# A change to a kernel

A Trainium2 kernel in Tile. Each change is traced through the code before it is run; then its result is given, and at the end why.

## The inputs

From the reference program:

~~~python
kernel_name = 'mk_macaron_d2_jaxref_r8_8c9dd1'
~~~

The reference program's inputs, by name, type and shape:

~~~text
L0_attn_x: float32 [4, 512, 128]
L0_attn_W_qkv: float32 [128, 3072]
L0_attn_RF: float32 [16, 64, 64]
L0_attn_W_out: float32 [1024, 128]
L0_attn_b_out: float32 [128]
L0_ffn_w_gate: float32 [16, 128]
L0_ffn_w1_e: float32 [16, 64, 128]
L0_ffn_w3_e: float32 [16, 64, 128]
L0_ffn_w2_e: float32 [16, 128, 64]
L0_ffn_w1_s: float32 [128, 128]
L0_ffn_w3_s: float32 [128, 128]
L0_ffn_w2_s: float32 [128, 128]
L1_attn_w_qkv: float32 [128, 3072]
L1_attn_w_o: float32 [1024, 128]
L1_attn_log_p: float32 [16, 1, 1]
L1_attn_log_a: float32 [16, 1, 1]
L1_attn_w1: float32 [32, 32]
L1_attn_b1: float32 [32]
L1_attn_w2: float32 [32, 16]
L1_attn_b2: float32 [16]
L1_ffn_Wg: float32 [128, 512]
L1_ffn_bg: float32 [512]
L1_ffn_Wu: float32 [128, 512]
L1_ffn_bu: float32 [512]
L1_ffn_Wd: float32 [512, 128]
L1_ffn_bd: float32 [128]
L1_ffn_Wq: float32 [128, 512]
L1_ffn_keys: float32 [4, 64, 2, 64]
L1_ffn_down_embed: float32 [512, 128]
L1_ffn_up_embed: float32 [512, 128]
~~~

## The kernel

This version passes the check below. Parts that the changes do not touch are left out, as marked.

~~~python
from contextlib import ExitStack
import numpy as np
import concourse.bass as bass
import concourse.tile as tile
from concourse import mybir
from concourse._compat import with_exitstack
from concourse.masks import make_identity
FP = mybir.dt.float32
AF = mybir.ActivationFunctionType
ALU = mybir.AluOpType
AX = mybir.AxisListType
PSUM = bass.MemoryType.PSUM
DRAM = bass.MemoryType.DRAM
P = 128
NB, SEQ, DIM = 4, 512, 128
NT = NB * SEQ // P
BT = SEQ // P
H, DH = 16, 64
NHP = H // 2
EPS_LN = 1e-5
NE, FE = 16, 64
NG = 4
NCH = NE * FE // P
PH, NK, TK, NX = 4, 64, 8, 512
NXC = NX // P
NEAR, NFAR = TK * NK, TK * TK
ALL = NEAR + NFAR
GQ = 8
XTOP = SEQ - GQ
RW = 640
KW = XTOP + P
GW = XTOP + 20
TW = XTOP + 72
ORDERED = {getattr(mybir.EngineType, e) for e in ("PE", "DVE", "Activation", "Pool")}
MASKED = -1.0e30
LOWEST = -3.0e38
TAKEN = -2.9e38
def bc(ap, axis, n):
    shape = list(ap.shape)
    shape.insert(axis, n)
    return ap.unsqueeze(axis).to_broadcast(shape)
# ... lines 42 to 47 stand in the diff
        nc = self.nc
        const = ctx.enter_context(tc.tile_pool(name="const", bufs=1, reuse_waits="tile"))
        self.const = const
        self.xs, self.pinned = [], False
        self.tokens()
        self.ident = const.tile([P, P], FP, tag="ident", name="ident")
        make_identity(nc, self.ident)
        self.nhalf = const.tile([P, BT], FP, tag="nhalf", name="nhalf")
        nc.vector.memset(self.nhalf, -0.5)
    def tokens(self):
        x_tok = self.t["x"].flatten_outer_dims()
        for i in range(NT):
# ... lines 60 to 63 left out
    def load(self, pool, name, shape, src, eng=None):
        w = pool.tile(shape, FP, tag=name, name=name)
        ins = (eng or self.nc.sync).dma_start(w, src)
        if self.pinned:
            self.tc.keep_in_program_order(ins)
        return w
# ... lines 70 to 74 left out
    def norm_T(self, blk, sb, ps, ps_tag, keep=None):
# ... lines 76 to 88 left out
    def norm_T_apply(self, blk, sb, ps, ps_tag, stats, keep=None, bufs=2):
        nc = self.nc
        mv, rs = stats
        pt = ps.tile([P, SEQ], FP, tag=ps_tag, name="ln_pt")
        for i in range(BT):
            if keep is None:
                xn = sb.tile([P, DIM], FP, tag="ln_xn", name="ln_xn")
            else:
                xn = keep[:, i, :DIM]
# ... lines 98 to 101 left out
        xT = sb.tile([P, SEQ], FP, tag="ln_xT", name="ln_xT", bufs=bufs)
        nc.scalar.copy(xT, pt)
        return xT
    def norm_stats(self, i, sb):
        nc = self.nc
        st = sb.tile([P, 6], FP, tag="lt_st", name="lt_st")
        mv = sb.tile([P, 2], FP, tag="lt_mv", name="lt_mv")
        nc.vector.bn_stats(st, self.xs[i])
        nc.vector.bn_aggr(mv, st)
        rs = sb.tile([P, 1], FP, tag="lt_rs", name="lt_rs")
        nc.gpsimd.tensor_scalar(rs, mv[:, 1:2], EPS_LN, None, ALU.add)
        nc.gpsimd.tensor_tensor(rs, rs, self.nhalf[:, 0:1], ALU.pow)
        return mv, rs
    def norm_apply(self, i, sb, stats):
        mv, rs = stats
# ... lines 117 to 126 stand in the diff
        nc = self.nc
        d = sd.tile([NE, SEQ], FP, tag="rows", name="rows")
        for a, rows in parts:
            nc.sync.dma_start(d[rows, :], a)
        w = sb.tile([P, NE // 2, SEQ], FP, tag="spread", name="spread")
        for o in range(2):
            at = d[o::2, :]
            at = bass.AP(at.tensor, at.offset, [[0, DH], *at.ap])
            nc.sync.dma_start(w[o * DH : (o + 1) * DH], at)
        return w
    def residual(self, i, psum, scale):
        self.nc.vector.scalar_tensor_tensor(self.xs[i], psum, scale, self.xs[i], ALU.mult, ALU.add)
# ... lines 139 to 147 left out
    def moe(self, between=None):
        nc, tc = self.nc, self.tc
        with (
            tc.tile_pool(name="m_sb", bufs=2, reuse_waits="tile") as sb,
            tc.tile_pool(name="m_d", bufs=2, space=DRAM) as sd,
            tc.tile_pool(name="m_ps", bufs=5, space=PSUM, reuse_waits="tile") as ps,
            tc.tile_pool(name="m_ps1", bufs=1, space=PSUM, reuse_waits="tile") as ps1,
            tc.tile_pool(name="m_po", bufs=2, space=PSUM, reuse_waits="tile") as pso,
        ):
            def gate(blk):
                xT = self.norm_T(blk, sb, ps, "mm")
                pl = ps1.tile([P, BT, NE], FP, tag="gate", name="pl")
# ... lines 160 to 209 left out
                ws = sb.tile([P, BT], FP, tag="ws", name="ws")
# ... lines 211 to 214 left out
                pc = ps1.tile([NE, SEQ], FP, tag="gate", name="pcT")
                for i in range(BT):
                    nc.tensor.transpose(pc[:, i * P : (i + 1) * P], w[:, i, :], self.ident)
                cT = sb.tile([NE, SEQ], FP, tag="cT", name="cT")
# ... lines 219 to 221 left out
                hT = sb.tile([P, NCH + 1, SEQ], FP, tag="hT", name="hT")
                for c in range(NCH + 1):
                    pg = ps.tile([P, SEQ], FP, tag="mm", name="pg")
                    nc.tensor.matmul(pg, self.w1[:, c * P : (c + 1) * P], xT, start=True, stop=True)
                    pu = ps.tile([P, SEQ], FP, tag="mm", name="pu")
# ... lines 227 to 235 left out
                    po = pso.tile([P, DIM], FP, tag="po", name="po")
# ... lines 237 to 261 left out
    def linear_fold(self, pool):
        nc, tc = self.nc, self.tc
        self.wf = wf = pool.tile([P, 2, H * DH], FP, tag="wf", name="wf")
# ... lines 265 to 268 left out
        with tc.tile_pool(name="af_ps", bufs=4, space=PSUM, reuse_waits="tile") as ps:
# ... lines 270 to 290 left out
    def linear_attn(self):
        nc, tc, wf = self.nc, self.tc, self.wf
        with (
            tc.tile_pool(name="a_w", bufs=1, reuse_waits="tile") as wp,
            tc.tile_pool(name="a_sb", bufs=2, reuse_waits="tile") as sb,
            tc.tile_pool(name="a_d", bufs=2, space=DRAM) as sd,
            tc.tile_pool(name="a_ps", bufs=5, space=PSUM, reuse_waits="tile") as ps,
            tc.tile_pool(name="a_po", bufs=3, space=PSUM, reuse_waits="tile") as pso,
# ... lines 299 to 305 left out
                xn = sb.tile([P, BT, DIM + 1], FP, tag="xn", name="xn")
# ... lines 307 to 315 left out
                        pk = ps.tile([P, SEQ], FP, tag="mm", name="pk")
# ... lines 317 to 325 left out
                    pq = ps.tile([P, SEQ], FP, tag="mm", name="pq")
# ... lines 327 to 334 left out
                    pu = pso.tile([P, n, DIM + 1], FP, tag="po", name="pu")
# ... lines 336 to 353 left out
                pd = pso.tile([P, SEQ], FP, tag="po", name="pd")
# ... lines 355 to 379 left out
                    pt = ps.tile([P, 4, P], FP, tag="mm", name="pt")
# ... lines 381 to 383 left out
                    pm = ps.tile([P, 4, DIM], FP, tag="mm", name="pm")
# ... lines 385 to 400 left out
                    py = pso.tile([P, DIM], FP, tag="po", name="py")
# ... lines 402 to 414 left out
    def peer_weights(self, pool, soon):
        t, nc = self.t, self.nc
        D = NX
        self.wg = self.load(pool, "wg", [P, D], t["Wg"])
        self.wu = self.load(pool, "wu", [P, D], t["Wu"])
        self.wd = self.load(pool, "wd", [P, D // P, DIM], t["Wd"].rearrange("(c p) o -> p c o", p=P))
        self.bg = self.load(pool, "bg", [P, D // P], t["bg"])
        self.bu = self.load(pool, "bu", [P, D // P], t["bu"])
        self.bd = self.load(pool, "bd", [P, DIM], t["bd"].partition_broadcast(P))
        nc.gpsimd.tensor_scalar(self.bd, self.bd, 0.5, None, ALU.mult)
        self.downT = self.load(pool, "downT", [P, NX], t["downT"])
        self.up = self.load(pool, "up", [P, NXC, DIM], t["up"].rearrange("(c p) o -> p c o", p=P))
        self.wsim = pool.tile([P, 2 * PH * NK], FP, tag="wsim", name="wsim")
        self.wqT = self.load(soon, "wqT", [P, PH, DIM], t["WqT"].rearrange("(c p) i -> p c i", p=P))
        self.kT = self.load(soon, "keysT", [P, PH, NK], t["keysT"])
    def peer_fold(self):
        nc, tc = self.nc, self.tc
        with tc.tile_pool(name="pf_ps", bufs=1, space=PSUM, reuse_waits="tile") as ps:
            for odd in range(2):
                r = slice(odd * NK, (odd + 1) * NK)
                pm = ps.tile([P, PH, NK], FP, tag=f"pm{odd}", name="pm")
                for k in range(PH):
                    nc.tensor.matmul(
                        pm[:, k, :], self.wqT[r, k, :], self.kT[r, k, :], start=True, stop=True
# ... lines 439 to 452 stand in the diff
                    u.stats = self.norm_T_stats(blk, sb)
                def norm(u):
                    u.xT = self.norm_T_apply(u.blk, sb, ps, "mm", u.stats, bufs=1)
                    u.hT = sb.tile([P, NXC, SEQ], FP, tag="hT", name="hT")
                    u.sP = sb.tile([P, NXC, SEQ], FP, tag="sP", name="sP")
                def quarter(u, c):
                    pq = ps.tile([P, 2 * PH * NK], FP, tag="mm", name="psim")
                    nc.tensor.matmul(
                        pq, u.xT[:, c * P : (c + 1) * P], self.wsim, start=True, stop=True
                    )
                    sim = sb.tile([P, 2, PH, NK], FP, tag="sim", name="sim", bufs=4)
                    nc.scalar.copy(sim.rearrange("p a h k -> p (a h k)"), pq)
                    u.sims.append(sim)
                    cols = slice(c * P, (c + 1) * P)
                    pg = ps.tile([P, SEQ], FP, tag="mm", name="pg")
                    nc.tensor.matmul(pg, self.wg[:, cols], u.xT, start=True, stop=True)
                    pd = ps.tile([P, SEQ], FP, tag="mm", name="pd")
                    nc.tensor.matmul(pd, self.downT[:, cols], u.xT, start=True, stop=True)
                    pu = ps.tile([P, SEQ], FP, tag="mm", name="pu")
                    nc.tensor.matmul(pu, self.wu[:, cols], u.xT, start=True, stop=True)
                    g = sb.tile([P, SEQ], FP, tag="g", name="g")
                    nc.scalar.activation(g, pg, AF.Silu, bias=self.bg[:, c : c + 1])
                    nc.scalar.activation(u.sP[:, c, :], pd, AF.Silu)
# ... lines 476 to 593 stand in the diff
                e.turn()
                d.select()
                f.norm(i - 2)
                d.heads()
                f.scores(i - 3, 0)
                e.weigh()
                e.finish()
                f.copies(i - 3, 0)
                f.turned(i - 2)
                b.take(0)
                f.scores(i - 3, 1)
                f.copies(i - 3, 1)
# ... lines 606 to 612 stand in the diff
                if 0 < blk < NB:
                    blocks[blk].quarter(part)
                f.scores(i - 3, 2)
                f.copies(i - 3, 2)
                nc.scalar.preload_act_table_set("natural_log_exp_and_others")
                b.norm8()
# ... lines 619 to 623 left out
                if part == 1 and 0 < blk + 1 < NB:
# ... lines 625 to 628 left out
    def attn_weights(self, pool, first):
# ... lines 630 to 637 left out
        for q in range(4):
            at = slice(q * H2, (q + 1) * H2)
# ... lines 640 to 686 left out
        self.near = keep.tile([4, H, TW], FP, tag="near", name="near")
        for q in range(4):
            nc.sync.dma_start(self.near[q], rows1[:, 3 - q : 3 - q + TW])
    def peer_and_scores(self, sd):
        nc, tc = self.nc, self.tc
        with (
            tc.tile_pool(name="q_1", bufs=1, reuse_waits="tile") as s1,
            tc.tile_pool(name="q_sb", bufs=2, reuse_waits="tile") as sb,
            tc.tile_pool(name="q_s", bufs=4, reuse_waits="tile") as ss,
            tc.tile_pool(name="q_ps2", bufs=2, space=PSUM, reuse_waits="tile") as ps2,
        ):
            kT = {}
            class Tile:
                def __init__(u, n):
                    u.n, (u.b, u.ib) = n, divmod(n, BT)
                    u.J = (u.ib + 1) * P
                    u.stats = self.norm_stats(n, sb)
                def norm(u):
                    u.xn = self.norm_apply(u.n, sb, u.stats)
                def turned(u, ps):
                    u.xT = self.norm_turn(u.xn, sb, ps)
# ... lines 708 to 718 left out
                        p = ps.tile([P, 2, 2, P], FP, tag="mm", name="p")
# ... lines 720 to 742 left out
                        pv = ps.tile([P, SEQ], FP, tag="mm", name="pv")
# ... lines 744 to 773 left out
            class Then:
                def __init__(u, ps):
                    u.ps = ps
                def stats(u, n):
                    if 0 <= n < NT:
                        self.tiles.append(Tile(n))
                def norm(u, n):
                    if 0 <= n < NT:
                        self.tiles[n].norm()
                def turned(u, n):
                    if 0 <= n < NT:
                        self.tiles[n].turned(u.ps)
                def rotate(u, n, s):
                    if 0 <= n < NT:
                        self.tiles[n].rotate(s, u.ps)
                def rotated(u, n, s):
                    if 0 <= n < NT:
                        self.tiles[n].rotated(s)
                def scores(u, n, t):
                    if 0 <= n < NT:
                        self.tiles[n].scores(t)
                def copies(u, n, t):
                    if 0 <= n < NT:
                        self.tiles[n].copies(t)
                def values_in(u, n):
# ... lines 799 to 811 stand in the diff
            tc.manual_schedule(engines=ORDERED),
        ):
            vs = {}
            class Pair:
                def __init__(u, unit, g0):
                    u.unit, u.t, u.g0, u.n = unit, unit.t, g0, (4, 2, 1, 1)[unit.t.ib]
                    g1 = g0 + 2 * u.n - 1
                    u.gs = [g1 - k for k in range(2 * u.n)]
                    u.q0 = unit.q0 + g1 * GQ
                    u.J = u.t.ib * P + u.q0 + GQ
# ... lines 822 to 830 stand in the diff
                            bass.AP(
                                x.tensor, x.offset, [[SEQ, 4 * H], [-4 * H * SEQ, m], [1, J]]
                            ),
                        )
# ... lines 835 to 841 stand in the diff
                    ):
                        kind = int(step > 0)
                        pitch = (SEQ, TW)[kind]
                        nc.sync.dma_start(
                            G[kind::2, :, :J],
                            bass.AP(x.tensor, x.offset, [[pitch, 4 * H], [step, m], [1, J]]),
                        )
                    u.G = [G.rearrange("p (n s) w -> p s n w", s=4)[:, s, :, :J] for s in range(4)]
                def load(u):
                    J, m = u.J, 2 * u.n
                    u.F = sf.tile([P, m, SEQ // u.n], FP, tag="F", name="F")
                    for half in range(2):
                        x = u.t.S[u.q0 + 4 * half : u.q0 + 4 * half + 4]
                        nc.sync.dma_start(
                            u.F[half::2, :, :J],
                            bass.AP(
                                x.tensor, x.offset, [[SEQ, 4 * H], [-GQ * H * SEQ, m], [1, J]]
                            ),
                        )
                def masks(u):
                    J = u.J
                    base = self.kz[:, u.off : u.off + J]
                    win = bass.AP(base.tensor, base.offset, [base.ap[0], [GQ, 2 * u.n], [1, J]])
                    nc.gpsimd.tensor_tensor(u.F[:, :, :J], u.F[:, :, :J], win, ALU.add)
                    if J < u.t.J:
                        nc.gpsimd.memset(u.F[:, :, J : u.t.J], 0.0)
                def mix1(u, busy):
                    J, n, u.busy = u.J, u.n, busy
                    ph = psh.tile([P, 4, n, SEQ // n], FP, tag="four", name="ph")
                    for x in range(4):
                        for r in range(4):
                            at = slice(32 * r, 32 * (r + 1))
                            nc.tensor.matmul(
                                ph[32 * x : 32 * (x + 1), r, :, :J],
                                self.w1s[at],
                                u.G[x ^ 1][at],
                                start=True,
# ... lines 879 to 885 stand in the diff
                        x = ht
                    nc.scalar.activation(ht, x, AF.Gelu, bias=self.b1)
                def mix2(u):
                    J = u.J
                    pf = [ps.tile([P, u.n, SEQ // u.n], FP, tag="one", name="pf") for _ in range(2)]
                    for r in range(4):
                        for c in range(2):
                            at = slice(c * DH, (c + 1) * DH)
                            nc.tensor.matmul(
                                pf[c][32 * r : 32 * (r + 1), :, :J],
                                self.w2b[at].rearrange("p h a -> p (h a)"),
                                u.ht[at, r, :, :J],
# ... lines 898 to 914 left out
                def exps(u):
                    mn, sm = u.unit.mn, u.unit.sm
                    for k, g in enumerate(u.gs):
                        F = u.F[:, k, : u.J]
                        nc.scalar.activation(
                            F,
                            F,
                            AF.Exp,
                            bias=mn[:, g : g + 1],
                            scale=-1.0,
                            accum_out=sm[:, g : g + 1],
                        )
                def turn(u):
                    nj, m = u.t.ib + 1, 2 * u.n
                    if not u.g0:
                        wT = s1.tile([P, BT * H * DH], FP, tag="wT", name="wT")
                        u.unit.wT = wT[:, : nj * H * u.unit.nq].rearrange(
                            "p (j h q) -> p j h q", j=nj, h=H
                        )
                    w, j1 = min(m, 4), 4 // min(m, 4)
                    for j0 in range(0, nj, j1):
                        js = range(j0, min(j0 + j1, nj))
                        for s0 in range(0, m, w):
                            pt = ps.tile([P, SEQ], FP, tag="one", name="pt")
                            for j in js:
                                for s in range(w):
                                    at = ((j - j0) * w + s) * P
                                    nc.tensor.transpose(
                                        pt[:, at : at + P],
                                        u.F[:, m - 1 - s0 - s, j * P : (j + 1) * P],
                                        self.ident,
                                    )
                            q = (u.g0 + s0) * GQ
                            nc.vector.tensor_copy(
                                u.unit.wT[:, js.start : js.stop, :, q : q + w * GQ].rearrange(
                                    "p j h (r q) -> p j h r q", q=2
                                ),
                                pt[:, : len(js) * w * P].rearrange(
                                    "p (j r h q) -> p j h r q", j=len(js), h=H, q=2
                                ),
                            )
            class Unit:
                def __init__(u, t, q0):
                    u.t, u.q0, u.nq = t, q0, P if t.ib < 2 else P // 2
                    u.ng = u.nq // GQ
# ... lines 960 to 966 stand in the diff
                    nc.vector.reciprocal(u.sm, u.sm)
                def norms(u):
                    pn = ps.tile([u.ng, P], FP, tag="one", name="pn")
                    nc.tensor.transpose(pn, u.sm, self.ident)
                    sT = sb.tile([u.ng, H, 2, 4], FP, tag="sT", name="sT")
                    nc.vector.tensor_copy(sT, pn.rearrange("g (r h q) -> g h q r", h=H, q=2))
                    d = sd.tile([H, u.nq], FP, tag="sd", name="sd")
# ... lines 974 to 976 left out
                    u.rn = sb.tile([P, NHP, u.nq], FP, tag="rn", name="rn")
                    for o in range(2):
                        at = d[o::2, :]
                        at = bass.AP(at.tensor, at.offset, [[0, DH], *at.ap])
                        nc.sync.dma_start(u.rn[o * DH : (o + 1) * DH], at)
# ... lines 982 to 988 stand in the diff
                            for j in range(nj):
                                for o in range(2):
                                    h = 2 * c + o
                                    nc.tensor.matmul(
                                        po[o * DH : (o + 1) * DH, c, :],
                                        vs[u.t.n - u.t.ib + j][:, h * DH : (h + 1) * DH],
# ... lines 995 to 998 left out
                        to, rn = [
                            v.rearrange("p c (g q r) -> p c g q r", q=2, r=4)
                            for v in (u.t.aT[:, :, u.q0 + x : u.q0 + x + nq], u.rn[:, :, x : x + nq])
                        ]
                        po = po.rearrange("p c (g r q) -> p c g q r", q=2, r=4)
                        nc.vector.tensor_tensor(to, po, rn, ALU.mult)
            def project(t):
                py = ps.tile([P, DIM], FP, tag="one", name="py")
                for c in range(NHP):
                    nc.tensor.matmul(
                        py,
                        t.aT[:, c, :],
                        self.awo[:, c, :],
                        start=(c == 0),
# ... lines 1013 to 1049 stand in the diff
                    if p is p.unit.parts[-1]:
                        n = max(k + 1, p.unit.end + 5)
# ... lines 1052 to 1073 stand in the diff
    n = Net(ctx, tc, t)
    aw = ctx.enter_context(tc.tile_pool(name="aw", bufs=1, reuse_waits="tile"))
    pw = ctx.enter_context(tc.tile_pool(name="pw", bufs=1, reuse_waits="tile"))
    nd = ctx.enter_context(tc.tile_pool(name="nd", bufs=1, space=DRAM))
    projections = ExitStack()
    qw = projections.enter_context(
        tc.tile_pool(name="qw", bufs=1, side="right", reuse_waits="tile")
    )
    with tc.tile_pool(name="mw", bufs=1, reuse_waits="tile") as mw:
        n.moe_weights(mw)
        with (
            tc.tile_pool(name="lw", bufs=1, reuse_waits="tile") as lw,
            tc.tile_pool(name="k_sb", bufs=1, reuse_waits="tile") as ks,
            tc.tile_pool(name="k_d", bufs=1, space=DRAM) as kd,
        ):
            def between(ps):
# ... lines 1090 to 1092 left out
                n.peer_weights(pw, mw)
# ... lines 1094 to 1096 left out
            n.linear_fold(mw)
        n.peer_fold()
        n.linear_attn()
        n.moe()
# ... lines 1101 to 1111 stand in the diff
    ang = np.outer(np.arange(SEQ, dtype=f), inv).astype(f).T
    return np.concatenate([np.cos(ang)] * 4), np.concatenate([np.sin(ang)] * 4)
def laid_out(i):
    def cat(*a):
# ... lines 1116 to 1118 left out
    a["w1T"] = cat(i["L0_ffn_w1_e"].reshape(NE * FE, DIM).T, i["L0_ffn_w1_s"].T)
    a["w3T"] = cat(i["L0_ffn_w3_e"].reshape(NE * FE, DIM).T, i["L0_ffn_w3_s"].T)
    a["w2T"] = np.concatenate(
        [i["L0_ffn_w2_e"].transpose(0, 2, 1).reshape(NE * FE, DIM), i["L0_ffn_w2_s"].T]
# ... lines 1123 to 1134 left out
    keys = i["L1_ffn_keys"].transpose(2, 0, 3, 1).reshape(PH, 2, NK, NK)
# ... lines 1136 to 1162 left out
~~~

## The check

Each version is built for the chip and then run in the instruction-level simulator with its race detector on. The run must end, and the outputs must be finite and agree with the reference within bounds. A version can fail by a data race, a semaphore race, a deadlock, NaN or inf, wrong values, a read of memory that it has not written, or a refusal by the build. The simulator fills memory that was never written with NaN and refuses most reads of bytes that still belong to an earlier tile. Tile gives a tile its slot at its first write; tiles of one tag take their slots in the order in which the code first writes them, while other ready work may be reordered; a deadlock over slots is found when the kernel is built. The race detector takes semaphore waits and drains, with what follows from them, as order. Queue order serves between TensorE's matmuls and transposes, except in the row-tile case below; on another engine it does not order a compute instruction's write after an earlier compute instruction's read, whatever the distance. It also counts as data races, when nothing orders them, two engines on one PSUM bank and 32-partition quadrant, reads included; two matmuls from different row tiles of one tiling mode into one bank and quadrant; and two Pool instructions in which different Q7 cores both read or both write the same 16 partitions, the cores being counted from each operand's start partition. A wait on an engine's compute instruction covers its earlier compute instructions. Most reads of SBUF or PSUM bytes last written under another tensor's name are refused, padding included.

## Change 1, to the kernel above

~~~diff
--- before.py
+++ after.py
@@ -42,6 +42,122 @@
 def rows(q):
     a = q % 4 * 2 * H + q // 4
     return slice(a, a + 2 * H - 1, 2)
+class Route:
+    def __init__(u, net, i, sb, ps, tag, spare=False):
+        u.net, u.nc, u.i, u.sb, u.ps, u.tag, u.spare = net, net.nc, i, sb, ps, tag, spare
+    def best(u):
+        nc, sb = u.nc, u.sb
+        u.top8 = sb.tile([P, 2, PH, TK], FP, tag="best", name="best")
+        for h in range(PH):
+            nc.vector.max(u.top8[:, 1, h, :], u.sim[:, 1, h, :])
+            nc.vector.max(u.top8[:, 0, h, :], u.sim[:, 0, h, TK:])
+    def near(u):
+        nc, sb = u.nc, u.sb
+        u.al = sb.tile([P, PH, NEAR + 2 * NFAR], FP, tag="al", name="al")
+        for h in range(PH):
+            nc.gpsimd.tensor_tensor(
+                u.al[:, h, :NEAR].rearrange("p (i j) -> p i j", j=NK),
+                bc(u.sim[:, 0, h, :TK], 2, NK),
+                bc(u.sim[:, 1, h], 1, TK),
+                ALU.add,
+            )
+    def far(u):
+        nc = u.nc
+        for k, x in enumerate((u.top8[:, 0], u.sim[:, 0, :, :TK])):
+            at = NEAR + k * NFAR
+            nc.gpsimd.tensor_tensor(
+                u.al[:, :, at : at + NFAR].rearrange("p h (i j) -> p h i j", j=TK),
+                bc(x, 3, TK),
+                bc(u.top8[:, 1], 2, TK),
+                ALU.add,
+            )
+    def tops(u, *heads):
+        if not heads[0]:
+            u.top = u.sb.tile([P, PH, TK], FP, tag="top", name="top")
+        for h in heads:
+            u.nc.vector.max(u.top[:, h, :], u.al[:, h, NEAR:])
+        if heads[-1] == PH - 1:
+            u.least = u.sb.tile([P, PH], FP, tag="least", name="least")
+            u.nc.vector.tensor_scalar(u.least, u.top[:, :, 0], -1.0, None, ALU.mult)
+    def replace(u, *heads):
+        if not heads[0]:
+            u.rep = u.sb.tile([P, PH, ALL], FP, tag="rep", name="rep", bufs=1 if u.spare else 2)
+        for h in heads:
+            u.nc.vector.match_replace(
+                u.rep[:, h, :], u.top[:, h, :], u.al[:, h, :ALL], LOWEST
+            )
+    def take(u, half):
+        for h in (2 * half, 2 * half + 1):
+            u.tops(h)
+            u.replace(h)
+    def norm8(u):
+        nc, sb = u.nc, u.sb
+        ex = sb.tile([P, PH, TK], FP, tag="ex", name="ex")
+        u.z = sb.tile([P, PH], FP, tag="z", name="z")
+        for h in range(PH):
+            nc.scalar.activation(
+                ex[:, h, :],
+                u.top[:, h, :],
+                AF.Exp,
+                bias=u.least[:, h : h + 1],
+                accum_out=u.z[:, h : h + 1],
+            )
+        nc.scalar.activation(u.z, u.z, AF.Ln)
+    def shift(u):
+        nc = u.nc
+        nc.vector.tensor_tensor(u.z, u.least, u.z, ALU.subtract)
+    def exps(u):
+        nc = u.nc
+        if u.spare:
+            u.wt = u.al[:, :, :ALL]
+        else:
+            u.wt = u.sb.tile([P, PH, ALL], FP, tag="wt", name="wt")
+        for h in range(PH):
+            nc.scalar.activation(
+                u.wt[:, h, :], u.al[:, h, :ALL], AF.Exp, bias=u.z[:, h : h + 1]
+            )
+    def select(u):
+        u.nc.vector.scalar_tensor_tensor(u.wt, u.rep, TAKEN, u.wt, ALU.is_lt, ALU.mult)
+    def heads(u):
+        nc, sb = u.nc, u.sb
+        nc.gpsimd.tensor_tensor(u.wt[:, 0:2], u.wt[:, 0:2], u.wt[:, 2:4], ALU.add)
+        u.ws = sb.tile([P, ALL + 1], FP, tag="ws", name="ws", bufs=1 if u.spare else 2)
+        nc.gpsimd.tensor_tensor(u.ws[:, :ALL], u.wt[:, 0], u.wt[:, 1], ALU.add)
+        x = u.net.xs[u.i]
+        nc.gpsimd.tensor_tensor(x, x, u.net.bd, ALU.add)
+    def last(u):
+        nc = u.nc
+        ws = u.ws
+        nc.vector.tensor_reduce(
+            ws[:, ALL : ALL + 1], ws[:, NEAR - 1 : ALL], AX.X, ALU.add
+        )
+        nc.vector.tensor_copy(ws[:, NEAR - 1 : NEAR], ws[:, ALL : ALL + 1])
+    def turn(u):
+        nc, ps = u.nc, u.ps
+        u.pw = ps.tile([P, NXC, P], FP, tag=u.tag, name="pw")
+        for c in range(NXC):
+            nc.tensor.transpose(u.pw[:, c, :], u.ws[:, c * P : (c + 1) * P], u.net.ident)
+        u.po = ps.tile([P, DIM], FP, tag=u.tag, name="po")
+        for c in range(NXC):
+            nc.tensor.matmul(
+                u.po,
+                u.hT[:, c, :],
+                u.net.wd[:, c, :],
+                start=(c == 0),
+                stop=False,
+            )
+    def weigh(u):
+        nc, sb = u.nc, u.sb
+        u.cT = sb.tile([P, NXC, P], FP, tag="cT", name="cT", bufs=1 if u.spare else 2)
+        nc.vector.tensor_tensor(u.cT, u.pw, u.sP, ALU.mult)
+    def finish(u):
+        nc = u.nc
+        for c in range(NXC):
+            nc.tensor.matmul(
+                u.po, u.cT[:, c, :], u.net.up[:, c, :], start=False, stop=(c == NXC - 1)
+            )
+    def add(u):
+        u.net.residual(u.i, u.po, 0.5)
 class Net:
     def __init__(self, ctx, tc, t):
         self.tc, self.nc, self.t = tc, tc.nc, t
@@ -117,10 +233,10 @@
         xn = sb.tile([P, DIM], FP, tag="lt_xn", name="lt_xn")
         self.nc.vector.tensor_scalar(xn, self.xs[i], mv[:, 0:1], rs, ALU.subtract, ALU.mult)
         return xn
-    def norm_turn(self, xn, sb, ps):
-        pt = ps.tile([P, P], FP, tag="mm", name="lt_pt")
+    def norm_turn(self, xn, sb, ps, tag="mm", bufs=2):
+        pt = ps.tile([P, P], FP, tag=tag, name="lt_pt")
         self.nc.tensor.transpose(pt, xn, self.ident)
-        xT = sb.tile([P, P], FP, tag="lt_xT", name="lt_xT")
+        xT = sb.tile([P, P], FP, tag="lt_xT", name="lt_xT", bufs=bufs)
         self.nc.scalar.copy(xT, pt)
         return xT
     def spread(self, sb, sd, parts):
@@ -439,14 +555,14 @@
                     )
                 dst = self.wsim.rearrange("p (k o n) -> p k o n", o=2, n=NK)
                 nc.vector.tensor_copy(dst[:, :, odd, :], pm)
-    def peer(self, then=None):
+    def peer(self, then):
         nc, tc = self.nc, self.tc
         with (
             tc.tile_pool(name="p_sb", bufs=2, reuse_waits="tile") as sb,
-            tc.tile_pool(name="p_ps", bufs=4 if then else 8, space=PSUM, reuse_waits="tile") as ps,
+            tc.tile_pool(name="p_ps", bufs=4, space=PSUM, reuse_waits="tile") as ps,
             tc.manual_schedule(engines=ORDERED),
         ):
-            blocks, state = {}, {}
+            blocks = {}
             class Block:
                 def __init__(u, blk):
                     u.blk, u.sims = blk, []
@@ -476,118 +592,22 @@
                     nc.vector.scalar_tensor_tensor(
                         u.hT[:, c, :], pu, self.bu[:, c : c + 1], g, ALU.add, ALU.mult
                     )
-            class Route:
-                def __init__(u, i):
-                    u.i, (u.blk, u.k) = i, divmod(i, BT)
-                    u.sim = blocks[u.blk].sims[u.k]
-                def best(u):
-                    u.top8 = sb.tile([P, 2, PH, TK], FP, tag="best", name="best")
-                    for h in range(PH):
-                        nc.vector.max(u.top8[:, 1, h, :], u.sim[:, 1, h, :])
-                        nc.vector.max(u.top8[:, 0, h, :], u.sim[:, 0, h, TK:])
-                def sums(u):
-                    u.al = sb.tile([P, PH, NEAR + 2 * NFAR], FP, tag="al", name="al")
-                    for h in range(PH):
-                        nc.gpsimd.tensor_tensor(
-                            u.al[:, h, :NEAR].rearrange("p (i j) -> p i j", j=NK),
-                            bc(u.sim[:, 0, h, :TK], 2, NK),
-                            bc(u.sim[:, 1, h], 1, TK),
-                            ALU.add,
-                        )
-                    for k, x in enumerate((u.top8[:, 0], u.sim[:, 0, :, :TK])):
-                        at = NEAR + k * NFAR
-                        nc.gpsimd.tensor_tensor(
-                            u.al[:, :, at : at + NFAR].rearrange("p h (i j) -> p h i j", j=TK),
-                            bc(x, 3, TK),
-                            bc(u.top8[:, 1], 2, TK),
-                            ALU.add,
-                        )
-                def take(u, half):
-                    if not half:
-                        u.top = sb.tile([P, PH, TK], FP, tag="top", name="top")
-                        u.rep = sb.tile([P, PH, ALL], FP, tag="rep", name="rep")
-                    for h in (2 * half, 2 * half + 1):
-                        nc.vector.max(u.top[:, h, :], u.al[:, h, NEAR:])
-                        nc.vector.match_replace(
-                            u.rep[:, h, :], u.top[:, h, :], u.al[:, h, :ALL], LOWEST
-                        )
-                    if half:
-                        u.least = sb.tile([P, PH], FP, tag="least", name="least")
-                        nc.vector.tensor_scalar(u.least, u.top[:, :, 0], -1.0, None, ALU.mult)
-                def norm8(u):
-                    ex = sb.tile([P, PH, TK], FP, tag="ex", name="ex")
-                    u.z = sb.tile([P, PH], FP, tag="z", name="z")
-                    for h in range(PH):
-                        nc.scalar.activation(
-                            ex[:, h, :],
-                            u.top[:, h, :],
-                            AF.Exp,
-                            bias=u.least[:, h : h + 1],
-                            accum_out=u.z[:, h : h + 1],
-                        )
-                    nc.scalar.activation(u.z, u.z, AF.Ln)
-                def shift(u):
-                    nc.vector.tensor_tensor(u.z, u.least, u.z, ALU.subtract)
-                def exps(u):
-                    u.wt = sb.tile([P, PH, ALL], FP, tag="wt", name="wt")
-                    for h in range(PH):
-                        nc.scalar.activation(
-                            u.wt[:, h, :], u.al[:, h, :ALL], AF.Exp, bias=u.z[:, h : h + 1]
-                        )
-                def select(u):
-                    wf = u.wt.rearrange("p h k -> p (h k)")
-                    nc.vector.scalar_tensor_tensor(
-                        wf, u.rep.rearrange("p h k -> p (h k)"), TAKEN, wf, ALU.is_lt, ALU.mult
-                    )
-                def heads(u):
-                    nc.gpsimd.tensor_tensor(u.wt[:, 0:2], u.wt[:, 0:2], u.wt[:, 2:4], ALU.add)
-                    u.ws = sb.tile([P, ALL + 1], FP, tag="ws", name="ws")
-                    nc.gpsimd.tensor_tensor(u.ws[:, :ALL], u.wt[:, 0], u.wt[:, 1], ALU.add)
-                    x = self.xs[u.i]
-                    nc.gpsimd.tensor_tensor(x, x, self.bd, ALU.add)
-                def last(u):
-                    ws = u.ws
-                    nc.vector.tensor_reduce(
-                        ws[:, ALL : ALL + 1], ws[:, NEAR - 1 : ALL], AX.X, ALU.add
-                    )
-                    nc.vector.tensor_copy(ws[:, NEAR - 1 : NEAR], ws[:, ALL : ALL + 1])
-                def turn(u):
-                    u.pw = ps.tile([P, NXC, P], FP, tag="mm", name="pw")
-                    for c in range(NXC):
-                        nc.tensor.transpose(u.pw[:, c, :], u.ws[:, c * P : (c + 1) * P], self.ident)
-                    hT = blocks[u.blk].hT
-                    u.po = ps.tile([P, DIM], FP, tag="mm", name="po")
-                    for c in range(NXC):
-                        nc.tensor.matmul(
-                            u.po,
-                            hT[:, c, u.k * P : (u.k + 1) * P],
-                            self.wd[:, c, :],
-                            start=(c == 0),
-                            stop=False,
-                        )
-                def weigh(u):
-                    u.cT = sb.tile([P, NXC, P], FP, tag="cT", name="cT")
-                    sP = blocks[u.blk].sP
-                    nc.vector.tensor_tensor(u.cT, u.pw, sP[:, :, u.k * P : (u.k + 1) * P], ALU.mult)
-                def finish(u):
-                    for c in range(NXC):
-                        nc.tensor.matmul(
-                            u.po, u.cT[:, c, :], self.up[:, c, :], start=False, stop=(c == NXC - 1)
-                        )
-                def add(u):
-                    self.residual(u.i, u.po, 0.5)
             blocks[0] = Block(0)
             blocks[0].norm()
             for c in range(BT):
                 blocks[0].quarter(c)
-            more = then(ps) if then else None
+            f = then(ps)
             tiles = {}
             no = type("No", (), {"__getattr__": lambda u, name: lambda *a: None})()
-            for i in range(-3, NT + (3 if then else 1)):
+            for i in range(-3, NT + 3):
                 if i + 3 < NT:
-                    tiles[i + 3] = Route(i + 3)
+                    blk, k = divmod(i + 3, BT)
+                    u = tiles[i + 3] = Route(self, i + 3, sb, ps, "mm")
+                    u.sim = blocks[blk].sims[k]
+                    u.hT, u.sP = [
+                        x[:, :, k * P : (k + 1) * P] for x in (blocks[blk].hT, blocks[blk].sP)
+                    ]
                 a, b, c, d, e = [tiles.get(i + k, no) for k in (3, 2, 1, 0, -1)]
-                f = more or no
                 blk, part = divmod(i + 4, BT)
                 c.shift()
                 c.exps()
@@ -606,7 +626,8 @@
                 a.best()
                 e.add()
                 f.stats(i - 1)
-                a.sums()
+                a.near()
+                a.far()
                 b.take(1)
                 f.rotate(i - 2, 1)
                 f.rotated(i - 2, 1)
@@ -799,13 +820,13 @@
                     if 0 <= n < NT:
                         self.tiles[n].values_in(u.ps)
             self.peer(Then)
-    def attn(self):
+    def attn(self, out):
         nc, tc = self.nc, self.tc
         with (
             tc.tile_pool(name="t_1", bufs=1, reuse_waits="tile") as s1,
             tc.tile_pool(name="t_sb", bufs=2, reuse_waits="tile") as sb,
             tc.tile_pool(name="t_f", bufs=10, reuse_waits="tile") as sf,
-            tc.tile_pool(name="t_g", bufs=3, reuse_waits="tile") as sg,
+            tc.tile_pool(name="t_e", bufs=2, reuse_waits="tile") as se,
             tc.tile_pool(name="t_d", bufs=4, space=DRAM) as sd,
             tc.tile_pool(name="t_ph", bufs=1, space=PSUM, reuse_waits="tile") as psh,
             tc.tile_pool(name="t_ps", bufs=4, space=PSUM, reuse_waits="tile") as ps,
@@ -822,9 +843,16 @@
                     u.off = XTOP - u.t.ib * P - u.q0
                 def load_hidden(u):
                     J, m = u.J, 4 * u.n
+                    w = rows4.pop(0)
+                    rows4.append(w)
                     if u.n == 1:
-                        w = fixed.pop(0)
-                        fixed.append(w)
+                        if w not in fixed:
+                            fixed.append(w)
+                            x = self.near
+                            nc.sync.dma_start(
+                                w[1::2],
+                                bass.AP(x.tensor, x.offset, [[TW, 4 * H], [0, m], [1, GW]]),
+                            )
                         x, to = u.t.S[u.q0 + 4 : u.q0 + 8], w[0::2, 0, u.off : u.off + J]
                         nc.sync.dma_start(
                             bass.AP(to.tensor, to.offset, [to.ap[0], [GW + 4, m], [1, J]]),
@@ -835,7 +863,10 @@
                         ats = [u.off + 4 * s for s in range(m)]
                         u.G = [w[:, s : s + 1, a : a + J] for s, a in enumerate(ats)]
                         return
-                    G = sg.tile([P, m, SEQ // u.n], FP, tag="G", name="G")
+                    if w in fixed:
+                        fixed.remove(w)
+                    G = w.rearrange("p m j -> p (m j)")[:, : 4 * SEQ]
+                    G = G.rearrange("p (m j) -> p m j", m=m)
                     for x, at, step in (
                         (u.t.S[u.q0 + 4 : u.q0 + 8], 0, -4 * H * SEQ),
                         (self.near[:, :, u.off :], u.off, 4),
@@ -879,7 +910,7 @@
                                 stop=True,
                                 tile_position=(32 * r, 32 * x),
                             )
-                    u.ht = sb.tile([P, 4, n, SEQ // n], FP, tag="ht", name="ht", bufs=3)
+                    u.ht = sb.tile([P, 4, n, SEQ // n], FP, tag="ht", name="ht")
                     x, ht = ph[:, :, :, :J], u.ht[:, :, :, :J]
                     if busy:
                         nc.vector.tensor_copy(ht, x)
@@ -960,7 +991,7 @@
                     u.mn = sb.tile([P, u.ng], FP, tag="mn", name="mn", bufs=3)
                     u.parts = [Pair(u, g) for g in range(0, u.ng, (8, 4, 2, 2)[t.ib])]
                 def softmax(u):
-                    u.sm = sb.tile([P, u.ng], FP, tag="sm", name="sm")
+                    u.sm = sb.tile([P, u.ng], FP, tag="sm", name="sm", bufs=2)
                     for p in u.parts:
                         p.exps()
                 def invert(u):
@@ -982,7 +1013,7 @@
                 def values(u):
                     nj, nq = u.t.ib + 1, P // 2
                     if not u.q0:
-                        u.t.aT = sb.tile([P, NHP, P], FP, tag="aT", name="aT")
+                        u.t.aT = s1.tile([P, NHP, P], FP, tag="aT", name="aT")
                     for x in range(0, u.nq, nq):
                         po = ps.tile([P, NHP, nq], FP, tag="one", name="po")
                         for c in range(NHP):
@@ -1013,37 +1044,89 @@
                         stop=(c == NHP - 1),
                     )
                 self.residual(t.n, py, 1.0)
-            fixed = [s1.tile([P, 4, GW], FP, tag=f"fixed{k}", name="fixed") for k in range(3)]
-            def fix(w):
-                x = self.near
-                for k in range(4):
-                    nc.sync.dma_start(
-                        w[1::2, k, :], bass.AP(x.tensor, x.offset, [[TW, 4 * H], [1, GW]])
-                    )
+            rows4 = [s1.tile([P, 4, GW], FP, tag=f"rows4_{k}", name="rows4") for k in range(3)]
+            fixed = []
+            class Experts(Route):
+                def __init__(u, i):
+                    Route.__init__(u, self, i, se, ps, "one", True)
+                    u.stats = self.norm_stats(i, se)
+                def norm(u):
+                    u.xn = self.norm_apply(u.i, se, u.stats)
+                def turned(u):
+                    u.xT = self.norm_turn(u.xn, se, ps, "one", 4)
+                def keys(u):
+                    pq = ps.tile([P, 2 * PH * NK], FP, tag="one", name="psim")
+                    nc.tensor.matmul(pq, u.xT, self.wsim, start=True, stop=True)
+                    u.sim = se.tile([P, 2, PH, NK], FP, tag="sim", name="sim", bufs=1)
+                    nc.scalar.copy(u.sim.rearrange("p a h k -> p (a h k)"), pq)
+                def dense(u):
+                    u.pd = pd = psh.tile([P, 4, NXC, P], FP, tag="four", name="pd")
+                    for k, w in enumerate((self.downT, self.wg, self.wu)):
+                        for c in range(NXC):
+                            nc.tensor.matmul(
+                                pd[:, k, c, :],
+                                w[:, c * P : (c + 1) * P],
+                                u.xT,
+                                start=True,
+                                stop=True,
+                            )
+                    u.sP = se.tile([P, NXC, P], FP, tag="sP", name="sP", bufs=1)
+                    u.hT = se.tile([P, NXC, P], FP, tag="hT", name="hT", bufs=1)
+                    nc.scalar.activation(u.sP, pd[:, 0], AF.Silu)
+                    for c in range(NXC):
+                        nc.scalar.activation(
+                            u.hT[:, c, :], pd[:, 1, c, :], AF.Silu, bias=self.bg[:, c : c + 1]
+                        )
+                def gate(u):
+                    for c in range(NXC):
+                        nc.vector.scalar_tensor_tensor(
+                            u.hT[:, c, :],
+                            u.pd[:, 2, c, :],
+                            self.bu[:, c : c + 1],
+                            u.hT[:, c, :],
+                            ALU.add,
+                            ALU.mult,
+                        )
+                def store(u):
+                    nc.sync.dma_start(out[u.i * P : (u.i + 1) * P, :], self.xs[u.i])
+                    stored.append(u.i)
             units = [Unit(t, q) for t in self.tiles for q in range(0, P, P if t.ib < 2 else P // 2)]
             pairs = [p for u in units for p in u.parts]
-            todo, late = {}, {}
+            todo, middle, late, stored = {}, {}, {}, []
             def at(k, f, *a):
                 todo.setdefault(k, []).append((f, a))
-            lead, lag = 2, 2
-            turns, busy = [], False
-            for k in range(-lead, len(pairs) + lag + 12):
-                n = k + lead
-                if 0 <= k < len(fixed):
-                    fix(fixed[k])
+            waiting, mixed, turns = list(pairs), {}, []
+            ready, routed, last_u = [], None, None
+            dense, busy, k = -1, False, 0
+            def load(n):
                 if n < len(pairs):
-                    p = pairs[n]
-                    p.load_hidden()
-                    p.load()
-                    if p is p.unit.parts[0] and not p.unit.q0:
-                        v = s1.tile([P, H * DH], FP, tag=f"v{p.t.ib}", name="v", bufs=2)
-                        nc.sync.dma_start(v, p.t.v)
-                        vs[p.t.n] = v
-                second = pairs[k - lag] if 0 <= k - lag < len(pairs) else None
+                    pairs[n].load_hidden()
+                    pairs[n].load()
+            def values_of(t):
+                v = s1.tile([P, H * DH], FP, tag="v", name="v", bufs=6)
+                nc.sync.dma_start(v, t.v)
+                vs[t.n] = v
+            def finished(t):
+                u = Experts(t.n)
+                at(k + 1, u.norm)
+                end(k + 1, u.turned)
+                end(k + 2, ready.append, u)
+            def end(k, f, *a):
+                late.setdefault(k, []).append((f, a))
+            def run(todo):
+                for f, a in todo.pop(k, ()):
+                    f(*a)
+            load(0)
+            load(1)
+            while len(stored) < NT:
+                if waiting and dense != k:
+                    load(len(pairs) - len(waiting) + 2)
+                second = mixed.pop(k - 2, None)
+                if second and second is second.unit.parts[0] and not second.unit.q0:
+                    values_of(second.t)
                 if second and not second.busy:
                     second.mix2()
-                for f, a in todo.pop(k, ()):
-                    f(*a)
+                run(todo)
                 if turns and turns[0][1] <= k:
                     p = turns.pop(0)[0]
                     p.turn()
@@ -1052,22 +1135,57 @@
                         at(n, p.unit.values)
                         if p.unit.q0 + p.unit.nq == P:
                             at(n + 1, project, p.t)
+                            end(n + 1, finished, p.t)
+                run(middle)
                 if second and second.busy:
                     second.mix2()
-                if 0 <= k < len(pairs):
-                    pairs[k].mix1(busy)
-                if 0 <= k + 1 < len(pairs):
-                    pairs[k + 1].masks()
-                for f, a in late.pop(k, ()):
-                    f(*a)
-                busy = second is not None and second is second.unit.parts[-1]
-                if busy:
-                    full = second.unit
+                if dense == k:
+                    last_u.dense()
+                elif waiting:
+                    p = waiting.pop(0)
+                    p.mix1(busy)
+                    mixed[k] = p
+                    if waiting:
+                        waiting[0].masks()
+                run(late)
+                full = second.unit if second and second is second.unit.parts[-1] else None
+                experts = None
+                if routed and k >= routed.soonest and (full or not waiting and not mixed):
+                    experts, routed = routed, None
+                busy = full is not None or experts is not None
+                if not routed and ready:
+                    u = routed = ready.pop(0)
+                    u.keys()
+                    u.soonest = k + 5
+                    end(k + 1, u.near)
+                    at(k + 2, u.best)
+                    end(k + 2, u.far)
+                    end(k + 3, u.tops, 0, 1, 2, 3)
+                    end(k + 4, u.replace, 0, 1)
+                    end(k + 5, u.replace, 2, 3)
+                if experts:
+                    nc.scalar.preload_act_table_set("natural_log_exp_and_others")
+                    experts.norm8()
+                if full:
                     full.softmax()
                     full.end = k
-                    late[k + 2] = [(full.invert, ())]
+                    end(k + 2, full.invert)
                     at(k + 3, full.norms)
                     turns.extend((p, k + 2) for p in full.parts)
+                if experts:
+                    u = last_u = experts
+                    dense = k + 3
+                    middle.setdefault(k + 1, []).extend([(u.shift, ()), (u.exps, ())])
+                    middle[k + 4] = [(u.gate, ())]
+                    end(k + 4, u.select)
+                    end(k + 4, u.heads)
+                    end(k + 6, u.last)
+                    middle.setdefault(k + 7, []).extend(
+                        (g, ()) for g in (u.turn, u.weigh, u.finish)
+                    )
+                    end(k + 7, u.add)
+                    at(k + 11, u.store)
+                k += 1
 @with_exitstack
 def net(ctx: ExitStack, tc: tile.TileContext, t: dict, out: bass.AP):
     nc = tc.nc
@@ -1101,11 +1219,7 @@
     with tc.tile_pool(name="sd", bufs=NT, space=DRAM) as sd:
         n.peer_and_scores(sd)
         projections.close()
-        n.attn()
-    n.peer()
-    out_tok = out.flatten_outer_dims()
-    for i in range(NT):
-        (nc.sync if i % 2 else nc.scalar).dma_start(out_tok[i * P : (i + 1) * P, :], n.xs[i])
+        n.attn(out.flatten_outer_dims())
 def rope_tables():
     f = np.float32
     inv = f(1.0) / np.power(f(10000.0), np.arange(0, DH, 2, dtype=f) / f(DH))
~~~

### Trace

1. The diff in order, without judgement.
- `Route` becomes a module class. `take` is split into `tops` and `replace`, and `sums` into `near` and `far`. With `spare`, `rep`, `ws` and `cT` have `bufs=1`, and `wt` is a view of `al`.
- `norm_turn` gains `tag` and `bufs`.
- `peer(then)` always has `then`, and builds `Route(self, i + 3, sb, ps, "mm")` with sliced `hT` and `sP`.
- `attn(out)`: pool `t_g` goes and `t_e` (bufs 2) comes. The `fixed` tiles become `rows4`, serving all pair sizes. `ht` goes from 3 to 2 buffers, `aT` to one, and `v` to one tag of 6.
- A new `Experts(Route)` takes PSUM tags "one" and "four".
- The `for k` loop becomes `while len(stored) < NT`, with `todo`, `middle` and `late`.
- `net` drops the final `peer` and the final stores.

2. PSUM. `pd` is [P, 4, 4, 128] fp32, 8 KiB or four banks, the same as `ph` [P, 4, n, 512/n]. "four" has one buffer and "one" has four, eight banks in all. `dense` writes `pd` at iteration k+3 in place of a `mix1`. `gate` reads its last part in `run(middle)` at k+4, ahead of that iteration's `mix1`. The slot is free in program order. Each matmul is a complete group with `start=True`, so clearing a bank's bits costs nothing (the Trainium skill's PSUM page: bits are cleared, not data). Closed.

3. SBUF in `attn`. Given up per partition: `t_g` 3×8192 = 24576, `v` 2×4096 = 8192, `ht` 8192, `aT` 4096; total 45056 bytes. Added: `al` 2×10240, `rep` 9216, `ws` 2308, `cT`, `sim`, `sP` and `hT` 2048 each, `best` 512, `top` 256, `ex` 256, `lt_xn` 1024, `lt_xT` 2048, and about 300 of small tiles; roughly 44.6 thousand bytes. The change does not grow by this count. The absolute total depends on left-out lines. Closed as far as the growth goes.

4. `rows4`. Tile width is 4×524 = 2096 elements, and the flat view takes 2048. When n is 1, `w[1::2]` is filled from `near` once while `w` stays in `fixed`. A wide pair removes `w` from `fixed`, so the next narrow use refills it. The even rows are rewritten at pitch GW+4 from `u.off`, exactly the elements read at `u.off + 4*s`. Closed.

5. Start of the new loop. The old loop began at k = -2, and at k = -1 ran `pairs[k + 1].masks()`, which is pair 0. The new code runs `load(0)`, `load(1)`, then at k = 0 `p = waiting.pop(0)`, `p.mix1(busy)`, and `waiting[0].masks()`, which is pair 1. Is pair 0 masked anywhere? No printed line does it. Pair 0 has ib = 0, g0 = 0, n = 4, g1 = 7, q0 = 56, J = 64, while `u.t.J` = 128. Its `memset(u.F[:, :, J : u.t.J], 0.0)` is therefore missing. `turn` transposes `u.F[:, ..., 0:128]`, so columns 64 to 127 are read unwritten in a first-use slot of tag "F". The additive mask is lost as well. This is a fault on execution, if the build gets that far.

6. Timing of units. Per batch the pairs are 2, 4, 4+4, 4+4. With no dense slot yet, pair j is mixed at k = j and becomes `second` at j+2. Unit ends (`full`) fall at k = 3 (tile 0), 7 (tile 1), 11 and 15 (tile 2), 19 and 23 (tile 3).
- Tile 0: turns at 5 and 6; n = max(7, 8) = 8; `finished` runs in late[9]; `ready.append` is in late[11].
- Tile 1: turns at 9 to 12; n = max(13, 12) = 13; `finished` in late[14]; `ready.append` in late[16].

7. Routing. At k = 11 tile 0 becomes `routed`, `soonest` = 16, with `replace` in late[15] and late[16]. k = 15 is too early for `experts`. At k = 19 `full` is set and 19 ≥ 16, so `experts` = tile 0 and `routed` = None. `ready` has held tile 1 since 16, so `if not routed and ready:` pops it in the same iteration.

8. What is queued at k = 19, in code order? First, for tile 1, `end(k + 4, u.replace, 0, 1)` appends to late[23]. Only afterwards, in the second `if experts:`, `end(k + 4, u.select)` appends tile 0's select to late[23]. `run` walks the list in order: tile 1's `replace` precedes tile 0's `select`.

9. Can the slot serve that order? `replace(0, 1)` has `heads[0] == 0`, so it makes a `rep` tile with `bufs=1 if u.spare else 2`; `Experts` passes `True`, giving one slot. Tile 0's `rep` holds it from late[15], and its reader is `scalar_tensor_tensor(u.wt, u.rep, ...)` in `select`. Tile 1's `match_replace` needs the slot at its first write, hence tile 0's release, hence tile 0's `select`. Both are `nc.vector` instructions, and `tc.manual_schedule(engines=ORDERED)` includes "DVE", so the earlier cannot be passed. `match_replace` waits for an instruction behind it on its own queue. The cycle closes.

10. Could another order rescue it? A reordering would need DVE outside `ORDERED`. An empty `ready` at 19 is excluded by step 6, and no dense iteration occurs before 22, so the counts hold. The old code had two `rep` buffers.

11. Other single buffers. `sim` is last read in late[k'+2], and the next `keys` comes at least five iterations later. `hT` and `sP` are read by `turn` and `weigh` at k+7, and the next `dense` is at k+8 at the earliest. `cT` is next written after `finish`. `ws` is next written at k+9 or later, after `turn` at k+7. `al` has two slots, with the next `near` at k+1. `middle[k + 4] = [...]` overwrites nothing, since earlier experts lie five or more iterations back. These close.

12. Weighing. Two faults are certain from the printed lines. The slot cycle on `rep` is found while the kernel is built, before any read executes. The unmasked pair 0 would show only in the simulator. The forecast is a deadlock: tile 1's `replace` waits for the sole `rep` slot, held until tile 0's later `select` on the same ordered engine.

Verdict before the run: it deadlocks (chance of passing: 3 in 100).

### Result

The version deadlocked.

~~~text
DeadlockException: Deadlock detected!
Tile rep_8108 (needed by I-8109, InstMatchReplace from kernel.py::86) is waiting for a slot of tag 'rep' (without tag= or offset=, a tile's tag is its name) of pool 't_e' (bufs=1); all of that tag's slots are held by rep_7513.
Tile F_8412 (needed by I-8413, InstDMACopy from kernel.py::886) is waiting for a slot of tag 'F' (without tag= or offset=, a tile's tag is its name) of pool 't_f' (bufs=10); all of that tag's slots are held by F_7530, F_7582, F_7682, F_7738, F_7807, F_7865, F_8055, F_8131, F_8172, F_8301.
Tile v_8841 (needed by I-8842, InstDMACopy from kernel.py::1107) is waiting for a slot of tag 'v' (without tag= or offset=, a tile's tag is its name) of pool 't_1' (bufs=6); all of that tag's slots are held by v_6615, v_6722, v_6934, v_7533, v_8175, v_8415.
If the tiles on a line above must be live at the same time, raise bufs= for their tag or give some of them another tag.
  line 1273, in kernel: with tile.TileContext(nc) as tc:
~~~

## Trying a fix

Steps 8 and 9 found it: `rep_8108` is tile 1's, `rep_7513` tile 0's; the `F` and `v` lines follow. `select` must precede that `replace`. Step 5's unmasked pair 0 is mended too, as is `lt_xT`: queued tiles hold its four slots, so normalising moves to the pop.

~~~diff
--- before.py
+++ after.py
@@ -1108,8 +1108,5 @@
                 vs[t.n] = v
             def finished(t):
-                u = Experts(t.n)
-                at(k + 1, u.norm)
-                end(k + 1, u.turned)
-                end(k + 2, ready.append, u)
+                end(k + 2, ready.append, t.n)
             def end(k, f, *a):
                 late.setdefault(k, []).append((f, a))
@@ -1119,4 +1116,5 @@
             load(0)
             load(1)
+            pairs[0].masks()
             while len(stored) < NT:
                 if waiting and dense != k:
@@ -1155,5 +1153,7 @@
                 busy = full is not None or experts is not None
                 if not routed and ready:
-                    u = routed = ready.pop(0)
+                    u = routed = Experts(ready.pop(0))
+                    u.norm()
+                    u.turned()
                     u.keys()
                     u.soonest = k + 5
@@ -1177,6 +1177,5 @@
                     dense = k + 3
                     middle.setdefault(k + 1, []).extend([(u.shift, ()), (u.exps, ())])
-                    middle[k + 4] = [(u.gate, ())]
-                    end(k + 4, u.select)
+                    middle[k + 4] = [(u.gate, ()), (u.select, ())]
                     end(k + 4, u.heads)
                     end(k + 6, u.last)
~~~

`middle[k + 4]` runs before `late[k + 4]`, so `rep` is free for the next tile, and its own last `replace` ended by `late[k]`. Experts start three times per 25 iterations while four tiles finish; tile 12 would have wanted `lt_xT` at 83 with tiles 8 to 11 holding it. Now at most two are live. No buffer grows. The main risk is the SBUF total or a fault in left-out lines. Chance of passing: 80 in 100.

The patched version passed the check.

The run confirms that the patched version builds and agrees with the reference in the simulator; it was not run on a chip. Moving `select` cures the slot cycle. The hunks for `masks` and for `norm` and `turned` were not tested alone, so the count of tile 12 at 83 remains a hand count. Given up is the overlap in which a queued tile was normalised and transposed iterations before its `keys`.

## Why change 1 failed

The rule is in the code: with one slot and one ordered engine, the old tile's last reader has to be issued before the new tile's first write. Before the change `p_sb` gave `rep` two buffers, and in each iteration of `peer` `d.select()` came before `b.take(0)`, which made the next `rep`. For `Experts` the change kept neither: it left one buffer and let the order in which calls are appended to `late` decide.

On a chip. The build stops while the instructions are being ordered, so no program exists and nothing reaches a chip.

The trace in hindsight. Steps 7 to 9 decided it, and they hold. Recounted: unit ends at 3, 7, 11, 15, 19, 23; `ready.append` in `late[11]` and `late[16]`; 45056 bytes given up against about 44.6 thousand added.

The result bears out step 10: with the calls in that order the scheduler found no way through. The patch changes the order in which the code makes the calls. Step 5's fault, pair 0 never masked, follows from the code (J = 64 against 128), but the build stopped first, so its effect was never run. The patched version masks pair 0 before the loop.

Step 11 did not count `lt_xT`, whose four slots were held from `turned` until `dense`. The patched version holds one only from the pop onward. Step 3 left the absolute space total to left-out lines; the patched version fits.

To carry over. When a software-pipelined schedule moves to a single-buffer tag on an ordered engine, list the calls on that tag by iteration, and within one iteration in the order in which they are run (here `todo`, `middle`, `late`, each in append order). Check that the old tile's last reader on that engine comes before the new tile's first write.
